# A change to a kernel

A Trainium2 kernel in raw Bass. Each change is traced through the code before it is run; then its result is given, and at the end why.

## The inputs

The reference program's inputs, by name, type and shape:

~~~text
x: float32 [625, 512]
src: int32 [20625]
dst: int32 [20625]
edge_type_2: int32 [20625]
L0_gnn_basis1: float32 [30, 512, 512]
L0_gnn_att1: float32 [2, 30]
L0_gnn_gate_w1: float32 [2, 512, 1]
L0_gnn_root1: float32 [512, 512]
L0_gnn_bias1: float32 [512]
L0_gnn_basis2: float32 [30, 512, 512]
L0_gnn_att2: float32 [2, 30]
L0_gnn_gate_w2: float32 [2, 512, 1]
L0_gnn_root2: float32 [512, 512]
L0_gnn_bias2: float32 [512]
L0_mix_W_qkv: float32 [512, 1536]
L0_mix_W_out: float32 [512, 512]
L0_mix_b_out: float32 [512]
L0_ffn_Wr: float32 [512, 8]
L0_ffn_br: float32 [8]
L0_ffn_W1: float32 [8, 512, 512]
L0_ffn_b1: float32 [8, 512]
L0_ffn_W2: float32 [8, 512, 512]
L0_ffn_b2: float32 [8, 512]
L1_gnn_W1: float32 [512, 128]
L1_gnn_b1: float32 [128]
L1_gnn_a1s: float32 [128]
L1_gnn_a1d: float32 [128]
L1_gnn_Wsk1: float32 [512, 128]
L1_gnn_bsk1: float32 [128]
L1_gnn_g1: float32 [128]
L1_gnn_be1: float32 [128]
L1_gnn_Wh1: float32 [16, 128, 512]
L1_gnn_bh1: float32 [16, 512]
L1_gnn_Wh2: float32 [16, 512, 128]
L1_gnn_bh2: float32 [16, 128]
L1_gnn_Wsk2: float32 [128, 1024]
L1_gnn_bsk2: float32 [1024]
L1_gnn_W2: float32 [128, 1024]
L1_gnn_b2: float32 [1024]
L1_gnn_a2s: float32 [1024]
L1_gnn_a2d: float32 [1024]
L1_gnn_g2: float32 [1024]
L1_gnn_be2: float32 [1024]
L1_gnn_Wsk3: float32 [1024, 512]
L1_gnn_bsk3: float32 [512]
L1_gnn_W3: float32 [1024, 512]
L1_gnn_b3: float32 [512]
L1_gnn_a3s: float32 [512]
L1_gnn_a3d: float32 [512]
L1_gnn_g3: float32 [512]
L1_gnn_be3: float32 [512]
L1_mix_Wq: float32 [512, 512]
L1_mix_Wkv: float32 [1024, 512]
L1_ffn_Wg: float32 [512, 8]
L1_ffn_W1: float32 [8, 512, 128]
L1_ffn_b1: float32 [8, 128]
L1_ffn_W2: float32 [8, 128, 512]
L1_ffn_b2: float32 [8, 512]
~~~

## The kernel

This version passes the check below. Parts that the changes do not touch are left out, as marked.

~~~python
from contextlib import ExitStack
import concourse.bass as bass
from concourse import mybir
ALU = mybir.AluOpType
ACT = mybir.ActivationFunctionType
AX_X = mybir.AxisListType.X
F32 = mybir.dt.float32
FR = mybir.dt.float32r
F16 = mybir.dt.float16
I32 = mybir.dt.int32
U32 = mybir.dt.uint32
P = 125
NT = 5
N = 625
# ... lines 15 to 20 left out
for _b in range(NT):
    _a = _b * N
    while _a < (_b + 1) * N:
        _e = min((_b + 1) * N, (_a // 512 + 1) * 512)
        PIECES.append((_b, _a, _e))
        _a = _e
# ... lines 27 to 33 stand in the diff
            if self.seen.get(id(s), 0) < v:
                self.seen[id(s)] = v
                waits.append((s, v))
        self.ops.append((waits, fn, inc))
        if inc:
# ... lines 39 to 51 stand in the diff
            if len(op) == 5:
                reg, least, n0, n, body = op
                with eng.If_lt(reg, least):
                    eng.wait_ge(self.sem, n0)
                    eng.sem_inc(self.sem, n)
# ... lines 57 to 59 left out
            waits, fn, inc = op
# ... lines 61 to 63 left out
            if inc:
                ins.then_inc(self.sem, 1)
def build(nc, A, out):
    ctx = ExitStack()
    with ctx:
        def sb(name, shape, dt=F32):
            return ctx.enter_context(nc.sbuf_tensor(name, shape, dt))
        def sem(name):
            return ctx.enter_context(nc.semaphore(name))
        PS = ctx.enter_context(nc.psum_tensor("PS", [128, 4096], F32))
        X = sb("X", [128, NT, 512])
        D0 = sb("D0", [128, NT, N])
        D1 = sb("D1", [128, NT, N])
        ident = sb("ident", [128, 128])
        iota = sb("iota", [128, N], F16)
        ones = sb("ones", [128, 128])
# ... lines 80 to 87 left out
        st = sb("st", [128, NT, 12])
        mv = sb("mv", [128, NT, 2])
        sd = sb("sd", [128, NT])
        rs = sb("rs", [128, NT])
# ... lines 92 to 94 left out
        fb1 = sb("fb1", [128, 8, 4])
        sm = sb("sm", [128, 6, NT, 8])
        smi = sb("smi", [128, NT, 8], U32)
        sc = sb("sc", [128, 10, NT])
        bh1 = sb("bh1", [128, 16, 4])
# ... lines 100 to 105 stand in the diff
        pcol = sb("pcol", [128, 1])
        icnt = sb("icnt", [1, 8], I32)
        key = sb("key", [128, NT])
        arena = (nc.sbuf_base + 63) // 64 * 64
        sb("slab", [128, 42048 + 16])
# ... lines 111 to 115 left out
        def ar(off, *dims, p=128):
            n = 1
            for d in dims:
                n *= d
            v = AR[0:p, off:off + n]
            if len(dims) == 1:
                return v
            names = "abcdefgh"[:len(dims)]
            return v.rearrange("p (%s) -> p %s" % (" ".join(names), " ".join(names)),
                               **{k: d for k, d in zip(names, dims)})
        oXN, oXT, oG, oZ, oW1, oW2, oR2, oRING, oA, oOT, oR1, oWO, oB = (
            0, 2560, 5120, 10240, 15440, 19536, 23632, 25680, 31824, 33872, 36400, 38448, 40496)
        s_pe, s_v, s_s, s_g = sem("s_pe"), sem("s_v"), sem("s_s"), sem("s_g")
        T, V, S, G = Queue(s_pe), Queue(s_v), Queue(s_s), Queue(s_g)
        Y = Queue(None)
        ve, se, ge, te, ye = nc.vector, nc.scalar, nc.gpsimd, nc.tensor, nc.sync
        all_loads = []
        def load(name, dst, src, *after):
            s = sem("d_" + name)
            def go(d=dst, r=src, s=s):
                ye.dma_start(d, r).then_inc(s, 16)
            Y(go, *after, inc=False)
            all_loads.append((s, 16))
            return (s, 16)
        slot_free = [[], [], [], []]
        slot_at = [0]
        def take():
            i = slot_at[0]
            slot_at[0] = (i + 1) % 4
            return i
        def sl(i, a, b, p=128):
            return PS[0:p, i * 1024 + a:i * 1024 + b]
        def mm(o, l, r, start, stop, *after, inc=False):
            return T(lambda: te.matmul(o, l, r, start=start, stop=stop), *after, inc=inc)
        def chain(o, pairs, *after):
            n = len(pairs)
            for i, pr in enumerate(pairs):
                t = mm(o, pr[0], pr[1], i == 0, i == n - 1, *(after if i == 0 else ()), *pr[2:], inc=(i == n - 1))
            return t
        def wide(i, pairs, *after):
            for a, b in WIDE:
                t = chain(sl(i, a, b), [(pr[0], pr[1][:, a:b], *pr[2:]) for pr in pairs], *after)
            return t
        def ts(o, i, s1, s2, op0, op1=None, *after, q=None):
            q = q or V
            e = ge if q is G else ve
            if op1 is None:
                return q(lambda: e.tensor_scalar(o, i, s1, None, op0), *after)
            return q(lambda: e.tensor_scalar(o, i, s1, s2, op0, op1), *after)
        def tt(o, a, b, op, *after, q=None):
            q = q or V
            e = ge if q is G else ve
            return q(lambda: e.tensor_tensor(o, a, b, op), *after)
        def stt(o, a, s, b, op0, op1, *after):
            return V(lambda: ve.scalar_tensor_tensor(out=o, in0=a, scalar=s, in1=b, op0=op0, op1=op1), *after)
        def ttr(o, a, b, init, op0, op1, acc, *after):
            return V(lambda: ve.tensor_tensor_reduce(out=o, in0=a, in1=b, scale=1.0, scalar=init, op0=op0, op1=op1,
                                                     accum_out=acc), *after)
        def vcopy(o, i, *after):
            return V(lambda: ve.tensor_copy(o, i), *after)
        def act(o, i, f, *after, bias=0.0, scale=1.0):
            if f == ACT.Copy:
                return S(lambda: se.activation(o, i, f, scale=scale), *after)
            return S(lambda: se.activation(o, i, f, bias=bias, scale=scale), *after)
        def evac(k, o, i, *after):
            return vcopy(o, i, *after) if k % 2 else act(o, i, ACT.Copy, *after)
        def col(v, c):
            return v[:, c * P:(c + 1) * P]
        t_x = load("x", X[0:P, :, :], A["x"].rearrange("(c p) f -> p c f", p=P))
# ... lines 185 to 195 left out
        s_ring = [sem("ring%d" % i) for i in range(3)]
# ... lines 197 to 212 left out
        for _ in range(3):
# ... lines 214 to 225 left out
        t_fb1 = load("fb1", fb1[:, :, :], A["fb1"])
        t_wg = load("wg", wg[:, :, :], A["L1_ffn_Wg"].rearrange("(k p) n -> p k n", p=128))
        t_bh1 = load("bh1", bh1[:, :, :], A["bh1"])
        t_bh2 = load("bh2", bh2[:, :], A["bh2"])
# ... lines 230 to 256 stand in the diff
                t = T(lambda k=k: te.transpose(sl(i, k * P, (k + 1) * P), src[0:P, c, (k0 + k) * 128:(k0 + k + 1) * 128],
                                               ident[0:P, 0:P]), *(list(after) + slot_free[i] + [t_id] if k == 0 else []),
                      inc=(k == nk - 1))
            t = evac(c, dstT[:, k0:k0 + nk, c * P:(c + 1) * P],
                     sl(i, 0, nk * P).rearrange("p (k n) -> p k n", k=nk), t)
            slot_free[i] = [t]
            return t
        XN = ar(oXN, NT, 512)
        XT = ar(oXT, 4, N)
        def gates(lay, c, t_in):
            i = take()
            t = chain(sl(i, 0, 2, P), [(XT[:, k, c * P:(c + 1) * P], gw[:, lay, k, :]) for k in range(4)],
                      t_in, t_gw, *slot_free[i])
# ... lines 270 to 276 stand in the diff
        def build_A(lay, *after):
            for r in range(2):
                t = ts(sm[0:120, r, 0, 0:4], dmask[0:120, r, :], att[0:120, lay, r:r + 1], None, ALU.mult, None,
                       t_att, t_dm, *after)
            for v in range(16):
                t2 = vcopy(Am[:, v, :, v].rearrange("p (r j) -> p r j", r=2),
# ... lines 283 to 287 left out
        def combos(l, tg, u, o, tA, *after):
# ... lines 289 to 291 left out
            r = mm(o, Am[:, u, :, :].rearrange("p m t -> p (m t)"), ring[:, groups.index((l, g)) % 3,
                   (t % 4) * 512:(t % 4 + 1) * 512], u == 0, u == 15, tok, tA, *(after if u == 0 else ()),
                   inc=(t % 4 == 3))
# ... lines 295 to 311 left out
        NS = len(SEGS)
# ... lines 313 to 329 left out
        slot_free[cs0] = slot_free[cs1] = [t_fl]
# ... lines 331 to 340 left out
        def units(n):
            for _ in range(n):
                u = unit[0]
                if u == 256:
                    return
                l, tg, q = u // 128, u % 128 // 16, u % 16
                tk = combos(l, tg, q, CB, unit[2], *unit[1])
                if q == 15:
                    unit[1] = combo_out(l, tg, CB, tk)
                unit[0] += 1
                if unit[0] == 128:
                    unit[2] = build_A(1, tk)
# ... lines 353 to 364 left out
        for g, (u, v) in enumerate(SEGS):
            first, last = g % 3 == 0, g % 3 == 2 or g == NS - 1
# ... lines 367 to 373 left out
            for b in range(NT):
                def block_mm(b=b, g=g, u=u, v=v):
                    with te.If_ne(regs[b], 0):
                        for t in range(u, v):
                            o = oh[g % 2 * 8 + t - u]
                            for blk, p0, p1 in PIECES:
                                if blk == b:
                                    te.matmul(PS[0:P, p0:p1], ar(o + 320, 320, p=P).bitcast(F16)[:, b * P:(b + 1) * P],
                                              ar(o, 320, p=P).bitcast(F16)[:, p0 - b * N:p1 - b * N],
                                              start=False, stop=False, skip_group_check=True)
                T(block_mm, t_oh[g], inc=False)
            x = T(lambda: te.matmul(PS[0:P, 0:512], zer[0:P, 0:P], zer[0:P, :], start=False, stop=True,
# ... lines 386 to 391 stand in the diff
                                 *([d0_tok[b], d1_tok[b]] if g > 2 else [])))
                for b in range(NT):
                    k = km[:, b, :]
                    a = act(k, k, ACT.Identity, kt[b], t_nm, bias=nmagic[0:P, :])
# ... lines 396 to 398 left out
                    if g <= 2:
                        d0_tok[b] = c
                        d1_tok[b] = G(lambda b=b, k=k: ge.tensor_copy(D1[0:P, b, :], k), a)
                    else:
                        d0_tok[b] = tt(D0[0:P, b, :], D0[0:P, b, :], kk[:, b, :], ALU.add, c, d0_tok[b], q=G)
# ... lines 404 to 410 stand in the diff
        t_D = [d0_tok, d1_tok]
        for i in range(4):
            slot_free[i] = list(t_flush) + list(t_cbs)
        t_adj_end = list(t_flush) + list(d0_tok) + list(d1_tok) + list(t_cbs)
        Wqkv = ar(oRING, 4, 1536)
        t_wqkv = load("wqkv", Wqkv, A["L0_mix_W_qkv"].rearrange("(k p) n -> p k n", p=128), *ring_done)
        R1 = ar(oR2, 4, 512)
        t_r1 = load("r1", R1, A["L0_gnn_root1"].rearrange("(k p) n -> p k n", p=128))
        def phi(o, i, tmpb, t, *after):
# ... lines 420 to 426 stand in the diff
            KS = ar(okv + 512, 4, 128)
            kr = ar(okr, NT, 512)
            vr = ar(okr + 2560, NT, 4, 130)
            tz = G(lambda: ge.memset(KV, 0.0), *after)
            t1 = G(lambda: ge.memset(vr[0:P, :, :, 128:129], 1.0), *after)
            tq, tkv = [], []
            tfree = [[], []]
            for m in range(4):
                i = take()
                t = wide(i, [(Wq[:, k, m * 128:(m + 1) * 128], XT[:, k, :]) for k in range(4)], t_w, *t_in, *slot_free[i])
                t = phi(qT[:, m, :], sl(i, 0, N), tb[m % 2], t, *after, *tfree[m % 2])
# ... lines 438 to 443 stand in the diff
                    t = chain(sl(i, 512 * j, 512 * j + 512, P), [(XT[:, k, c * P:(c + 1) * P], Wx(k)) for k in range(4)],
                              *slot_free[i])
                b = act(vr[0:P, c, :, 0:128], sl(i, 512, 1024, P).rearrange("p (m e) -> p m e", m=4), ACT.Copy, t, *after,
                        scale=vscale)
                a = phi(kr[0:P, c, :], sl(i, 0, 512, P), tb[c % 2][0:P, 0:512], t, *after, *tfree[c % 2])
# ... lines 449 to 454 stand in the diff
                    i = take()
                o = sl(i, m % 2 * 512, m % 2 * 512 + 129)
                t = chain(o, [(kr[0:P, c, m * 128:(m + 1) * 128], vr[0:P, c, m, 0:129]) for c in range(NT)],
                          t1, *tkv, *slot_free[i])
                a = vcopy(KV[0:64, m, 0:64], o[0:64, 0:64], t, tz)
                b = vcopy(KV[64:128, m, 64:128], o[64:128, 64:128], t, tz)
                d = ts(KS[:, m, :], bmask[:, :], o[:, 128:129], None, ALU.mult, None, t, t_bm)
# ... lines 462 to 468 stand in the diff
            r_ = []
            for r in range(2):
                o = GX[0:P, r, c, :, :, :].rearrange("p v j t -> p j v t")
                i = src[0:P, c, :].rearrange("p (j v t) -> p j v t", j=4, v=8)
                r_.append(ts(o, i, gate[0:P, c, r:r + 1], None, ALU.mult, None, t_g, *after))
            return r_
        def z_mul(t_gx, *after):
            D = (D0, D1)
            tz = []
            for r in range(2):
                for kc in range(4):
# ... lines 480 to 483 left out
                    t = evac(kc, ZT[:, r, kc, :], sl(i, 0, N), t, *after)
                    slot_free[i] = [t]
                    tz.append(t)
            return tz
        t_gx = []
# ... lines 489 to 497 stand in the diff
            i, j = take(), take()
            wide(i, [(KV[:, m, :], qT[:, m, :])], *tkv, *tq, *slot_free[i])
            t = wide(j, [(KS[:, m, :], qT[:, m, :])], *slot_free[j])
            a = ts(tb[m % 2], sl(j, 0, N), 1e-6, None, ALU.add, None, t, *tfree[0], *tfree[1])
# ... lines 502 to 508 left out
        for c in range(NT):
            i = take()
            cs = slice(c * P, (c + 1) * P)
# ... lines 512 to 525 left out
        t_l2, t_x1 = [], []
        for c in range(NT):
            i = take()
            cs = slice(c * P, (c + 1) * P)
# ... lines 530 to 551 left out
        C, MN = D0, D1
        t_c = []
        for b in range(NT):
            t = tt(C[0:P, b, :], D0[0:P, b, :], D1[0:P, b, :], ALU.add, *t_z2, q=G)
# ... lines 556 to 562 stand in the diff
            L = sl(i, 0, 40, P).rearrange("p (c e) -> p c e", e=8)
            for c in range(NT):
                pairs = [(XT[:, k, c * P:(c + 1) * P], wx[:, k, :]) for k in range(4)]
# ... lines 566 to 592 left out
        for c in range(NT):
            t = T(lambda c=c, i=i: te.transpose(sl(i, c * 128, c * 128 + P, 8), gm[:, c, :], ident[0:P, 0:P]), tg, *slot_free[i],
                  inc=(c == NT - 1))
        t_gmT = vcopy(gmT.rearrange("p (c n) -> p c n", c=NT),
                      sl(i, 0, 640, 8).rearrange("p (c n) -> p c n", c=NT)[:, :, 0:P], t, *t_l2)
        slot_free[i] = [t_gmT]
        t_acc = [None] * NT
# ... lines 600 to 605 left out
        M = sm[0:P, 5, :, :]
# ... lines 607 to 609 left out
        t2 = chain(sl(i, 512, 520, 1), [(ones[0:P, 0:1], M[:, c, :]) for c in range(NT)])
        t_cnt = vcopy(icnt[:, :], sl(i, 512, 520, 1), t2)
        t = tt(sm[0:P, 0, :, :], sl(i, 0, 40, P).rearrange("p (c e) -> p c e", e=8), M, ALU.mult, t)
        slot_free[i] = [t]
# ... lines 614 to 625 left out
        slot_free[i] = [t_kr]
# ... lines 627 to 683 left out
        def back(pq, yq, t_in):
            for c in range(NT):
                for w, y in enumerate((ysh, ysl)):
                    t = T(lambda c=c, y=y, w=w: te.matmul(
                        PS[0:P, 512 * c:512 * c + 512], PTx[pq][:, c * P:(c + 1) * P], y[yq][:, :],
                        start=False, stop=False, skip_group_check=True), *t_in,
                        inc=(c == NT - 1 and w == 1))
# ... lines 691 to 693 left out
        nreg = {q: ctx.enter_context(e.register("rows_%d" % k)) for k, (q, e) in enumerate(((T, te), (V, ve), (S, se)))}
# ... lines 695 to 699 left out
        for e in range(8):
# ... lines 701 to 706 left out
                t_xs = gather((e + 1) % 2, tS)
            tr = relu(e, 0, th)
            tw, ty = down(e, 0, q, tr)
# ... lines 710 to 718 stand in the diff
                a = gather(2, tS2)
                a = up(e, 2, 1, a)
# ... lines 721 to 726 stand in the diff
            if e + 4 < 8:
                load_expert(e + 4)
        tb_ = back(1, 1, t_back)
        for c in range(NT):
            t_acc[c] = stt(X[0:P, c, :], PS[0:P, 512 * c:512 * c + 512], sm[0:P, 3, c, 0:1], X[0:P, c, :], ALU.mult, ALU.add,
                           tb_, t_acc[c])
# ... lines 733 to 756 stand in the diff
        def load_heads(g):
            s = g % 4
            a = ar(oWH + 2048 * s, 2, 512)
            b = ar(oWH + 2048 * s + 1024, 2, 4, 128)
            def go1(g=g, a=a, s=s):
                ye.dma_start(a, A["L1_gnn_Wh1"][2 * g:2 * g + 2].rearrange("h p n -> p h n")).then_inc(s_wh[s], 16)
            Y(go1, *wh_free[s], inc=False)
            for j in range(2):
                def go2(g=g, b=b, s=s, j=j):
# ... lines 766 to 778 stand in the diff
            cs = slice(c * P, (c + 1) * P)
            for m in range(4):
                mm(sl(i, m * 128, (m + 1) * 128, P), qT[:, m, cs], KV[:, m, :], True, True, *tkv, *tq, *slot_free[i])
# ... lines 782 to 788 stand in the diff
            a = tt(z.rearrange("p (h e) -> p h e", h=8), sl(i, 0, 512, P).rearrange("p (h e) -> p h e", h=8),
                   sm[0:P, 1, c, :].unsqueeze(2).to_broadcast([P, 8, 64]), ALU.mult, b, *tfree[0], *tfree[1])
            slot_free[i] = [a]
# ... lines 792 to 879 stand in the diff
        bb2 = ar(oXN, 1024, p=2)
        t_bb2 = [load("bb2a", bb2[0:1, :], A["L1_gnn_b2"].rearrange("(a n) -> a n", a=1), *t_x1T, t_agg1),
                 load("bb2b", bb2[1:2, :], A["L1_gnn_bsk2"].rearrange("(a n) -> a n", a=1), *t_x1T, t_agg1)]
# ... lines 883 to 888 stand in the diff
        def head_att(h, th):
            w = wh[h // 2]
            i = take()
            t = wide(i, [(w[1][:, h % 2, k, :], HM[h % 2][:, k, :]) for k in range(4)], *th, *slot_free[i])
# ... lines 893 to 901 left out
        for h in range(16):
# ... lines 903 to 915 left out
            if h == 0:
                t_ac = V(lambda: ve.tensor_copy(acc, sg[0]), a)
            else:
                t_ac = tt(acc, acc, sg[h % 2], ALU.add, a, t_ac, q=V)
            sg_free[h % 2] = [t_ac]
# ... lines 921 to 944 stand in the diff
            cs = slice(c * P, (c + 1) * P)
            for j in range(2):
# ... lines 947 to 959 stand in the diff
            for k0 in (0, 4):
# ... lines 961 to 999 stand in the diff
        t = V(lambda: ve.reciprocal(sc[0:P, 1, :], sc[0:P, 0, :]), t)
        t = tt(sm[0:P, 4, :, 0:2], top, sc[0:P, 1, :].unsqueeze(2).to_broadcast([P, NT, 2]), ALU.mult, t)
        dg = ar(oG, 2, NT, P, p=P)
        TP = [ar(oG + 1250 + 625 * i, 625) for i in range(2)]
        tt_ = []
        for j in range(2):
            for c in range(NT):
                td = ts(dg[:, j, c, :], ident[0:P, 0:P], sm[0:P, 4, c, j:j + 1], None, ALU.mult, None, t, t_agg3)
            i = take()
            for c in range(NT):
                for a, b in ([(c * P, (c + 1) * P)] if c < 4 else [(500, 512), (512, 625)]):
                    x = mm(sl(i, a, b), ones[0:P, :], dg[:, j, c, a - c * P:b - c * P], True, True, td, *slot_free[i],
                           inc=(b == N))
# ... lines 1013 to 1031 left out
        s_out = sem("s_out")
        for c in range(NT):
# ... lines 1034 to 1038 left out
            def go(c=c):
                ye.dma_start(out[c * P:(c + 1) * P, :], X[0:P, c, :]).then_inc(s_out, 16)
# ... lines 1041 to 1098 left out
~~~

## The check

Each version is built for the chip and then run in the instruction-level simulator with its race detector on. The run must end, and the outputs must be finite and agree with the reference within bounds. A version can fail by a data race, a semaphore race, a deadlock, NaN or inf, wrong values, a read of memory that it has not written, or a refusal by the build. The simulator fills memory that was never written with NaN and refuses most reads of bytes that still belong to an earlier tile. The race detector takes semaphore waits and drains, with what follows from them, as order. Queue order serves between TensorE's matmuls and transposes, except in the row-tile case below; on another engine it does not order a compute instruction's write after an earlier compute instruction's read, whatever the distance. It also counts as data races, when nothing orders them, two engines on one PSUM bank and 32-partition quadrant, reads included; two matmuls from different row tiles of one tiling mode into one bank and quadrant; and two Pool instructions in which different Q7 cores both read or both write the same 16 partitions, the cores being counted from each operand's start partition. A wait on an engine's compute instruction covers its earlier compute instructions. Most reads of SBUF or PSUM bytes last written under another tensor's name are refused, padding included.

## Change 1, to the kernel above

~~~diff
--- before.py
+++ after.py
@@ -27,7 +27,7 @@
 WIDE = ((0, 512), (512, N))
 class Queue:
     def __init__(self, sem):
-        self.sem, self.n, self.ops, self.seen = sem, 0, [], {}
+        self.sem, self.n, self.ops, self.seen, self.open = sem, 0, [], {}, []
     def __call__(self, fn, *after, inc=True):
         waits = []
         for s, v in after:
@@ -39,13 +39,11 @@
             self.n += 1
         return (self.sem, self.n)
     def begin(self, reg, least):
-        self.kept = dict(self.seen)
-        self.outer = self.ops
+        self.open.append((reg, least, self.n, self.ops, dict(self.seen)))
         self.ops = []
-        self.cond = (reg, least, self.n)
     def end(self):
-        reg, least, n0 = self.cond
-        body, self.ops, self.seen = self.ops, self.outer, self.kept
+        reg, least, n0, outer, seen = self.open.pop()
+        body, self.ops, self.seen = self.ops, outer, seen
         self.ops.append((reg, least, n0, self.n - n0, body))
     def run(self, eng, ops=None):
         for op in self.ops if ops is None else ops:
@@ -100,6 +98,8 @@
         bh2 = sb("bh2", [128, 16])
         eb1 = sb("eb1", [128, 8])
         nmagic = sb("nmagic", [128, 1])
+        eps = sb("eps", [128, 1])
+        wa = sb("wa", [128, 2, 8])
         flags = sb("flags", [1, len(SEGS), NT])
         iflags = sb("iflags", [1, len(SEGS), NT], I32)
         tri = sb("tri", [128, P])
@@ -230,27 +230,39 @@
         t_eb1 = load("eb1", eb1[:, :], A["eb1"])
         t_ones = G(lambda: ge.memset(ones[:, :], 1.0))
         t_nm = G(lambda: ge.memset(nmagic[:, :], -MAGIC))
+        t_eps = G(lambda: ge.memset(eps[:, :], 1e-5))
         t_twos = G(lambda: ge.memset(twos[:, :], 2.0))
         t_zer = G(lambda: ge.memset(zer[:, :], 0.0))
         Am = ar(oA, 2, 4, 16, 16, p=120) if False else AR[0:120, oA:oA + 2048].rearrange(
             "p (v m t) -> p v m t", v=16, m=8)
         t_am0 = G(lambda: ge.memset(AR[0:120, oA:oA + 2048], 0.0))
-        def ln_rows(src, dst, F, *after, then=None):
+        def ln_stats(src, F, c, *after):
             n = max(1, F // 512)
             w = min(F, 512)
+            for j in range(n):
+                t = V(lambda c=c, j=j: ve.bn_stats(st[0:P, c, 6 * j:6 * j + 6], src[0:P, c, j * w:(j + 1) * w]),
+                      *(after if j == 0 else ()))
+            t = V(lambda c=c: ve.bn_aggr(mv[0:P, c, :], st[0:P, c, 0:6 * n]), t)
+            return act(sd[0:P, c:c + 1], mv[0:P, c, 1:2], ACT.Sqrt, t, t_eps, bias=eps[0:P, :])
+        def ln_scale(src, dst, c, t):
+            t = V(lambda c=c: ve.reciprocal(rs[0:P, c:c + 1], sd[0:P, c:c + 1]), t)
+            return ts(dst[0:P, c, :], src[0:P, c, :], mv[0:P, c, 0:1], rs[0:P, c:c + 1], ALU.subtract, ALU.mult, t)
+        def ln_rows(src, dst, F, per):
+            outs = []
+            t = None
             for c in range(NT):
-                for j in range(n):
-                    t = V(lambda c=c, j=j: ve.bn_stats(st[0:P, c, 6 * j:6 * j + 6], src[0:P, c, j * w:(j + 1) * w]), *after)
-            for c in range(NT):
-                t2 = V(lambda c=c: ve.bn_aggr(mv[0:P, c, :], st[0:P, c, 0:6 * n]), t)
-            t3 = ts(sd[0:P, :], mv[0:P, :, 1], 1e-5, None, ALU.add, None, t2)
-            t4 = act(sd[0:P, :], sd[0:P, :], ACT.Sqrt, t3)
-            t5 = V(lambda: ve.reciprocal(rs[0:P, :], sd[0:P, :]), t4)
-            outs = []
-            for c in range(NT):
-                outs.append(ts(dst[0:P, c, :], src[0:P, c, :], mv[0:P, c, 0:1], rs[0:P, c:c + 1],
-                               ALU.subtract, ALU.mult, t5))
-            return outs
+                n = ln_stats(src, F, c, *per[c])
+                if c:
+                    outs.append(ln_scale(src, dst, c - 1, t))
+                t = n
+            return outs + [ln_scale(src, dst, NT - 1, t)]
+        def ln_affine_lrelu(y, F, g, be, c, *after):
+            t = ln_stats(y, F, c, *after)
+            t = V(lambda c=c: ve.reciprocal(rs[0:P, c:c + 1], sd[0:P, c:c + 1]), t)
+            v = y[0:P, c, :]
+            t = stt(v, v, mv[0:P, c, 0:1], g[0][0:P, :], ALU.subtract, ALU.mult, t, g[1])
+            t = stt(v, v, rs[0:P, c:c + 1], be[0][0:P, :], ALU.mult, ALU.add, t, be[1])
+            return stt(v, v, 0.2, v, ALU.mult, ALU.max, t)
         def transposes(src, c, nk, dstT, *after, k0=0):
             i = take()
             for k in range(nk):
@@ -270,7 +282,7 @@
             t = act(gate[0:P, c, :], sl(i, 0, 2, P), ACT.Sigmoid, t)
             slot_free[i] = [t]
             return t
-        t_xn = ln_rows(X, XN, 512, t_x)
+        t_xn = ln_rows(X, XN, 512, [[t_x]] * NT)
         t_xt = [transposes(XN, c, 4, XT, t_xn[c]) for c in range(NT)]
         t_gate = [gates(0, c, t_xt[c]) for c in range(NT)]
         base = sc[0:120, 0:2, 0:4]
@@ -386,6 +398,7 @@
                                     skip_group_check=True))
             seg_done[g % 2] = [x]
             if last:
+                units(3)
                 t_flush, kt = [], []
                 for b in range(NT):
                     kt.append(ts(km[:, b, :], PS[0:P, b * N:(b + 1) * N], 1.0 / KEY, MAGIC, ALU.mult, ALU.add, x, t_fl,
@@ -404,7 +417,7 @@
                         d1_tok[b] = tt(D1[0:P, b, :], D1[0:P, b, :], k, ALU.add, a, d1_tok[b], q=G)
             if g + 2 < NS:
                 t_oh[g + 2] = one_hots(g + 2)
-            units(28 if last else 2)
+            units(25 if last else 2)
         units(256)
         t_cb2 = unit[1][0]
         t_cbs = unit[1]
@@ -420,7 +433,7 @@
             a = ts(tmpb, i, 0.0, None, ALU.min, None, t, *after)
             b = act(tmpb, tmpb, ACT.Exp, a)
             return stt(o, i, 0.0, tmpb, ALU.max, ALU.add, b)
-        def mix(Wq, Wk, Wv, vscale, oq, ot, okv, okr, t_w, t_in, *after):
+        def mix(got, Wq, Wk, Wv, vscale, oq, ot, okv, okr, t_w, t_in, *after):
             qT = ar(oq, 4, N)
             tb = [ar(ot + 625 * i, 625) for i in range(2)]
             KV = ar(okv, 4, 128)
@@ -438,6 +451,7 @@
                 tfree[m % 2] = [t]
                 slot_free[i] = [t]
                 tq.append(t)
+                yield
             for c in range(NT):
                 i = take()
                 for j, Wx in enumerate((Wk, Wv)):
@@ -449,6 +463,7 @@
                 tfree[c % 2] = [a]
                 slot_free[i] = [a, b]
                 tkv += [a, b]
+                yield
             tb_ = []
             for m in range(4):
                 if m % 2 == 0:
@@ -462,7 +477,8 @@
                 tb_ += [a, b, d]
                 if m % 2:
                     slot_free[i] = [d]
-            return qT, KV, KS, tq, tb_, tb, tfree
+                    yield
+            got += [qT, KV, KS, tq, tb_, tb, tfree]
         GX = ar(oG, 2, NT, 8, 4, 16)
         ZT = ar(oZ, 2, 4, N)
         def gx_rows(src, c, t_g, *after):
@@ -489,9 +505,11 @@
         for c in range(NT):
             t_gx += gx_rows(XN, c, t_gate[c], *t_adj_end)
         t_z = z_mul(t_gx, *t_adj_end)
-        qT, KV, KS, tq, tkv, tb, tfree = mix(
-            Wqkv[:, :, 0:512], lambda k: Wqkv[:, k, 512:1024], lambda k: Wqkv[:, k, 1024:1536], 1.0,
-            oOT, oOT + 2500, oA, 5060, t_wqkv, t_xt, *t_z, *t_adj_end)
+        got = []
+        for _ in mix(got, Wqkv[:, :, 0:512], lambda k: Wqkv[:, k, 512:1024], lambda k: Wqkv[:, k, 1024:1536], 1.0,
+                     oOT, oOT + 2500, oA, 5060, t_wqkv, t_xt, *t_z, *t_adj_end):
+            pass
+        qT, KV, KS, tq, tkv, tb, tfree = got
         OT = ar(oOT + 3750, 4, N)
         t_ot = []
         for m in range(4):
@@ -556,7 +574,7 @@
             bs = slice(b * P, (b + 1) * P)
             t = tt(C[0:P, b, bs], C[0:P, b, bs], ident[0:P, 0:P], ALU.add, t, t_id, q=G)
             t_c.append(ts(MN[0:P, b, :], C[0:P, b, :], 0.0, BIG, ALU.is_equal, ALU.mult, t))
-        t_xn = ln_rows(X, XN, 512, *t_x1, *t_l2)
+        t_xn = ln_rows(X, XN, 512, [[a, b] for a, b in zip(t_x1, t_l2)])
         t_xt = [transposes(XN, c, 4, XT, t_xn[c], *t_l2) for c in range(NT)]
         def softmax8(wx, t_wx, br, *after):
             i = take()
@@ -710,9 +728,10 @@
             if e:
                 tb_ = back((e - 1) % 2, (e - 1) % 2, t_back)
             t_back = (tP, ty)
+            for qq, en in ((T, te), (V, ve), (S, se)):
+                qq(lambda en=en, r=nreg[qq], e=e: en.reg_load(r, icnt[0:1, e:e + 1]), t_cnt, inc=False)
             for j in range(128, N, 128):
-                for qq, en in ((T, te), (V, ve), (S, se)):
-                    qq(lambda en=en, r=nreg[qq], e=e: en.reg_load(r, icnt[0:1, e:e + 1]), t_cnt, inc=False)
+                for qq in (T, V, S):
                     qq.begin(nreg[qq], j + 1)
                 tS2 = sel(2, e, j)
                 tP2 = selT(2, e, j)
@@ -721,6 +740,7 @@
                 a = relu(e, 1, a)
                 tw, ty2 = down(e, 1, (q + 1) % 2, a)
                 tb_ = back(2, (q + 1) % 2, (tP2, ty2))
+            for j in range(128, N, 128):
                 for qq in (T, V, S):
                     qq.end()
             exp_free[e % 4] = [tw]
@@ -733,24 +753,10 @@
         for i in range(4):
             slot_free[i] = [t_acc[-1], *g_free, *h_free, *y_free]
         t_ffn = tb_
-        oWH, oW1C, oSG, oXA, oBV, oPT, oHM = 31824, 40016, 40016, 41284, 15440, 22112, oRING
-        WC = ar(oW1C, 4, 256)
-        Wq1 = ar(oRING, 4, 512)
-        Wkv1 = ar(oRING + 2048, 4, 1024)
-        t_mq = load("mq", Wq1, A["WqT"].rearrange("(k p) n -> p k n", p=128), t_ffn)
-        t_mkv = load("mkv", Wkv1, A["WkvT"].rearrange("(k p) n -> p k n", p=128), t_ffn)
-        t_wc1 = load("wc1", WC[:, :, 0:128], A["L1_gnn_W1"].rearrange("(k p) n -> p k n", p=128), *t_l2, t_gmT, t_ffn)
-        t_wc2 = load("wc2", WC[:, :, 128:256], A["L1_gnn_Wsk1"].rearrange("(k p) n -> p k n", p=128), *t_l2, t_gmT, t_ffn)
-        bv, t_bv = {}, {}
-        o_ = oBV
-        for nm, F in (("a1s", 128), ("a1d", 128), ("g1", 128), ("be1", 128), ("a2s", 1024), ("a2d", 1024), ("g2", 1024),
-                      ("be2", 1024), ("a3s", 512), ("a3d", 512), ("g3", 512), ("be3", 512)):
-            bv[nm] = ar(o_, F, p=P)
-            t_bv[nm] = load(nm, bv[nm], A["L1_gnn_" + nm].rearrange("(a n) -> a n", a=1).to_broadcast([P, F]), t_ffn)
-            o_ += F
-        bb1 = ar(41912, 128, p=2)
-        t_bb1 = [load("bb1a", bb1[0:1, :], A["L1_gnn_b1"].rearrange("(a n) -> a n", a=1), t_ffn),
-                 load("bb1b", bb1[1:2, :], A["L1_gnn_bsk1"].rearrange("(a n) -> a n", a=1), t_ffn)]
+        oWH, oW1C, oSG, oXA, oBV, oPT, oHM, oTM, oE = 31824, 40016, 40016, 41284, 15440, 22112, oRING, 25300, 28425
+        WC = ar(oW1C, 2, 4, 128)
+        Wq1 = ar(oWH + 2048, 4, 512)
+        Wkv1 = ar(oWH + 4096, 4, 1024)
         s_wh = [sem("wh%d" % i) for i in range(4)]
         wh_free = [list(t_l2) + [t_cb2]] * 4
         wh = []
@@ -766,13 +772,113 @@
                     ye.dma_start(b[:, j, :, :], A["L1_gnn_Wh2"][2 * g + j].rearrange("(k p) n -> p k n", p=128)).then_inc(s_wh[s], 16)
                 Y(go2, inc=False)
             wh.append((a, b, (s_wh[s], 48 * (g // 4 + 1))))
-        for g in range(4):
-            load_heads(g)
-        t_xn = ln_rows(X, XN, 512, *t_acc, *t_xt)
+        t_mq = load("mq", Wq1, A["WqT"].rearrange("(k p) n -> p k n", p=128), *t_l2, t_cb2)
+        t_mkv = load("mkv", Wkv1, A["WkvT"].rearrange("(k p) n -> p k n", p=128), *t_l2, t_cb2)
+        load_heads(0)
+        t_wc1 = load("wc1", WC[:, 0, :, :], A["L1_gnn_W1"].rearrange("(k p) n -> p k n", p=128), *t_l2, t_gmT, t_ffn)
+        t_wc2 = load("wc2", WC[:, 1, :, :], A["L1_gnn_Wsk1"].rearrange("(k p) n -> p k n", p=128), *t_l2, t_gmT, t_ffn)
+        bv, t_bv = {}, {}
+        o_ = oBV
+        for nm, F in (("a1s", 128), ("a1d", 128), ("g1", 128), ("be1", 128), ("a2s", 1024), ("a2d", 1024), ("g2", 1024),
+                      ("be2", 1024), ("a3s", 512), ("a3d", 512), ("g3", 512), ("be3", 512)):
+            bv[nm] = ar(o_, F)
+            t_bv[nm] = load(nm, bv[nm], A["L1_gnn_" + nm].rearrange("(a n) -> a n", a=1).to_broadcast([128, F]), t_ffn)
+            o_ += F
+        bb1 = ar(41912, 128, p=2)
+        t_bb1 = [load("bb1a", bb1[0:1, :], A["L1_gnn_b1"].rearrange("(a n) -> a n", a=1), t_ffn),
+                 load("bb1b", bb1[1:2, :], A["L1_gnn_bsk1"].rearrange("(a n) -> a n", a=1), t_ffn)]
+        t_xn = ln_rows(X, XN, 512, [[a, t_ffn] for a in t_acc])
         t_xt = [transposes(XN, c, 4, XT, t_xn[c], t_ffn) for c in range(NT)]
-        qT, KV, KS, tq, tkv, tb, tfree = mix(
-            Wq1, lambda k: Wkv1[:, k, 0:512], lambda k: Wkv1[:, k, 512:1024], 1.0 / N,
-            oG, oG + 2500, oG + 3750, oZ, t_mq, t_xt + [t_mkv], t_ffn)
+        PT = ar(oPT, NT, N)
+        tM = ar(oTM, NT, N)
+        E = ar(oE, NT, N)
+        wab = [None, ar(oPT, 4, 128), ar(31552, 1, 128), ar(oSG, 8, 128)]
+        def score_weights(l, Wk, K, scr, t_w, *after):
+            t = None
+            for k in range(K):
+                for j, a in enumerate(("a%ds" % l, "a%dd" % l)):
+                    t = ttr(scr, Wk(k), bv[a], 0.0, ALU.mult, ALU.add, wa[:, j, k:k + 1], *t_w, t_bv[a], *after,
+                            *([t] if t else []))
+            for k in range(K):
+                t2 = ts(wab[l][:, k, :], ones[:, :], wa[:, 0, k:k + 1], None, ALU.mult, None, t, t_ones, *after)
+            return t2
+        def scores(l, xT, K, t_wa, *after):
+            i, j = take(), take()
+            t = wide(i, [(wab[l][:, k, :], xT[:, k, :]) for k in range(K)], t_wa, *after, *slot_free[i])
+            for c in range(NT):
+                t2 = chain(sl(j, c, c + 1, P), [(xT[:, k, c * P:(c + 1) * P], wa[:, 1, k:k + 1]) for k in range(K)],
+                           *slot_free[j])
+            for c in range(NT):
+                m = ttr(tM[0:P, c, :], sl(i, 0, N, P), MN[0:P, c, :], -3e38, ALU.add, ALU.max, sc[0:P, 2, c:c + 1], t,
+                        t_c[c], *after)
+            slot_free[i] = [m]
+            d = vcopy(sc[0:P, 1, :], sl(j, 0, NT, P), t2)
+            slot_free[j] = [d]
+            m = tt(sc[0:P, 3, :], sc[0:P, 2, :], sc[0:P, 1, :], ALU.add, m, d)
+            m = stt(sc[0:P, 4, :], sc[0:P, 3, :], 0.2, sc[0:P, 3, :], ALU.mult, ALU.max, m)
+            m = tt(sc[0:P, 5, :], sc[0:P, 1, :], sc[0:P, 4, :], ALU.subtract, m)
+            m = stt(sc[0:P, 6, :], sc[0:P, 1, :], 0.2, sc[0:P, 4, :], ALU.mult, ALU.subtract, m)
+            return m, t
+        def numerators(c, t):
+            a = act(E[0:P, c, :], tM[0:P, c, :], ACT.Exp, t, bias=sc[0:P, 5, c:c + 1])
+            b = act(tM[0:P, c, :], tM[0:P, c, :], ACT.Exp, bias=sc[0:P, 6, c:c + 1], scale=0.2)
+            x = tt(E[0:P, c, :], E[0:P, c, :], tM[0:P, c, :], ALU.max, a, b)
+            x = ttr(E[0:P, c, :], E[0:P, c, :], C[0:P, c, :], 0.0, ALU.mult, ALU.add, sc[0:P, 7, c:c + 1], x)
+            x = V(lambda c=c: ve.reciprocal(sc[0:P, 8, c:c + 1], sc[0:P, 7, c:c + 1]), x)
+            return ts(tM[0:P, c, 0:P], ident[0:P, 0:P], sc[0:P, 8, c:c + 1], None, ALU.mult, None, x)
+        def coefs(c, x, t_s):
+            i = take()
+            for s in range(NT):
+                y = mm(sl(i, s * 128, s * 128 + P, P), E[0:P, c, s * P:(s + 1) * P], tM[0:P, c, 0:P], True, True, x,
+                       *slot_free[i], inc=(s == NT - 1))
+            y = evac(c, PT[0:P, :, c * P:(c + 1) * P],
+                     sl(i, 0, 640, P).rearrange("p (s d) -> p s d", s=NT)[:, :, 0:P], y, t_s)
+            slot_free[i] = [y]
+            return y
+        h1r = ar(oXN, NT, 128)
+        x1r = ar(oXN + 640, NT, 128)
+        x1T = ar(oXN + 1280, 1, N)
+        acc = ar(oXN + 1920, 625)
+        got = []
+        steps = mix(got, Wq1, lambda k: Wkv1[:, k, 0:512], lambda k: Wkv1[:, k, 512:1024], 1.0 / N,
+                    oG, oG + 2500, oG + 3750, oZ, t_mq, t_xt + [t_mkv], t_ffn)
+        t_wa = score_weights(1, lambda k: WC[:, 0, k, :], 4, E[:, 0, 0:128], [t_wc1], t_ffn)
+        t_sc, t_s = scores(1, XT, 4, t_wa, t_ffn, *t_xt)
+        t_h, t_nm = [], []
+        for c in range(NT):
+            i = take()
+            t = chain(sl(i, 0, 128, P), [(XT[:, k, c * P:(c + 1) * P], WC[:, 0, k, :]) for k in range(4)], t_wc1, *t_xt,
+                      *slot_free[i])
+            t = act(h1r[0:P, c, :], sl(i, 0, 128, P), ACT.Copy, t, *t_xt)
+            slot_free[i] = [t]
+            t_h.append(t)
+        for c in range(NT):
+            t_nm.append(numerators(c, t_sc))
+            if c < 4:
+                next(steps)
+        t_pt = []
+        for c in range(NT):
+            t_pt.append(coefs(c, t_nm[c], t_s))
+            next(steps)
+        t_mw = slot_free[(slot_at[0] + 3) % 4]
+        for q in range(1, 4):
+            wh_free[q] = list(t_mw)
+            load_heads(q)
+        tl = []
+        for c in range(NT):
+            i = take()
+            cs = slice(c * P, (c + 1) * P)
+            t = chain(sl(i, 0, 128, P), [(PT[0:P, s, cs], h1r[0:P, s, :]) for s in range(NT)]
+                      + [(XT[:, k, cs], WC[:, 1, k, :]) for k in range(4)] + [(ones[0:2, 0:P], bb1)],
+                      *t_pt, *t_h, t_wc2, *t_bb1, *slot_free[i])
+            t_agg1 = t
+            t = act(x1r[0:P, c, :], sl(i, 0, 128, P), ACT.Copy, t)
+            slot_free[i] = [t]
+            tl.append(ln_affine_lrelu(x1r, 128, (bv["g1"], t_bv["g1"]), (bv["be1"], t_bv["be1"]), c, t))
+        for _ in steps:
+            pass
+        qT, KV, KS, tq, tkv, tb, tfree = got
+        t_x1T = [transposes(x1r, c, 1, x1T, tl[c]) for c in range(NT)]
         t_xm = []
         for c in range(NT):
             i = take()
@@ -782,7 +888,6 @@
             for m in range(4):
                 t = mm(sl(i, 512 + 2 * m, 514 + 2 * m, P), qT[:, m, cs],
                        KS[:, m, :].rearrange("p (h e) -> p h e", h=2)[:, :, 0], True, True, inc=(m == 3))
-            d = sc[0:P, 0:2, :].rearrange("p a b -> p (a b)")[:, 0:8]
             a = ts(sm[0:P, 0, c, :], sl(i, 512, 520, P), 1e-6, None, ALU.add, None, t)
             b = V(lambda c=c: ve.reciprocal(sm[0:P, 1, c, :], sm[0:P, 0, c, :]), a)
             z = tb[c % 2][0:P, 0:512]
@@ -792,88 +897,6 @@
             t = stt(X[0:P, c, :], z, float(N), X[0:P, c, :], ALU.mult, ALU.add, a, *t_xn)
             tfree[c % 2] = [t]
             t_xm.append(t)
-        t_mix = t
-        PT = ar(oPT, NT, N)
-        tM = ar(oHM, NT, N)
-        e1 = [ar(oHM + 3136 + 625 * i, 625, p=P) for i in range(2)]
-        e2 = [ar(oHM + 3136 + 1250 + 625 * i, 625, p=P) for i in range(2)]
-        def attention(h, F, a_s, a_d, scr, t_h, *after):
-            t = None
-            for c in range(NT):
-                t = ttr(scr, h[0:P, c, :], a_s[0], 0.0, ALU.mult, ALU.add, sc[0:P, 0, c:c + 1], t_h[c], a_s[1], *after,
-                        *([t] if t else []))
-                t = ttr(scr, h[0:P, c, :], a_d[0], 0.0, ALU.mult, ALU.add, sc[0:P, 1, c:c + 1], a_d[1], t)
-            dg = ar(oPT, NT, P, p=P)
-            for c in range(NT):
-                td = ts(dg[:, c, :], ident[0:P, 0:P], sc[0:P, 0, c:c + 1], None, ALU.mult, None, t, *after)
-            i = take()
-            for c in range(NT):
-                for a, b in ([(c * P, (c + 1) * P)] if c < 4 else [(500, 512), (512, 625)]):
-                    ts_ = mm(sl(i, a, b, P), ones[0:P, 0:P], dg[:, c, a - c * P:b - c * P], True, True, td, *slot_free[i],
-                             inc=(b == N))
-            for c in range(NT):
-                t = ttr(tM[0:P, c, :], sl(i, 0, N, P), MN[0:P, c, :], -3e38, ALU.add, ALU.max, sc[0:P, 2, c:c + 1], ts_,
-                        t_c[c], *after)
-            slot_free[i] = [t]
-            t = tt(sc[0:P, 3, :], sc[0:P, 2, :], sc[0:P, 1, :], ALU.add, t)
-            t = stt(sc[0:P, 4, :], sc[0:P, 3, :], 0.2, sc[0:P, 3, :], ALU.mult, ALU.max, t)
-            t = tt(sc[0:P, 5, :], sc[0:P, 1, :], sc[0:P, 4, :], ALU.subtract, t)
-            t = stt(sc[0:P, 6, :], sc[0:P, 1, :], 0.2, sc[0:P, 4, :], ALU.mult, ALU.subtract, t)
-            free = [[], []]
-            outs = []
-            for c in range(NT):
-                h2 = c % 2
-                a = act(e1[h2], tM[0:P, c, :], ACT.Exp, t, *free[h2], *after, bias=sc[0:P, 5, c:c + 1])
-                b = act(e2[h2], tM[0:P, c, :], ACT.Exp, bias=sc[0:P, 6, c:c + 1], scale=0.2)
-                x = tt(e1[h2], e1[h2], e2[h2], ALU.max, a, b)
-                x = ttr(e1[h2], e1[h2], C[0:P, c, :], 0.0, ALU.mult, ALU.add, sc[0:P, 7, c:c + 1], x)
-                x = V(lambda c=c: ve.reciprocal(sc[0:P, 8, c:c + 1], sc[0:P, 7, c:c + 1]), x)
-                dd = e2[h2][:, 0:P]
-                x = ts(dd, ident[0:P, 0:P], sc[0:P, 8, c:c + 1], None, ALU.mult, None, x)
-                i = take()
-                for s in range(NT):
-                    y = mm(sl(i, s * 128, s * 128 + P, P), e1[h2][:, s * P:(s + 1) * P], dd, True, True, x, *slot_free[i],
-                           inc=(s == NT - 1))
-                free[h2] = [y]
-                y = evac(c, PT[0:P, :, c * P:(c + 1) * P],
-                         sl(i, 0, 640, P).rearrange("p (s d) -> p s d", s=NT)[:, :, 0:P], y, ts_)
-                slot_free[i] = [y]
-                outs.append(y)
-            return outs
-        def affine_lrelu(y, F, g, be, tin):
-            outs = []
-            for c in range(NT):
-                t = tt(y[0:P, c, :], y[0:P, c, :], g[0], ALU.mult, tin[c], g[1], q=G)
-                t = tt(y[0:P, c, :], y[0:P, c, :], be[0], ALU.add, t, be[1], q=G)
-                outs.append(stt(y[0:P, c, :], y[0:P, c, :], 0.2, y[0:P, c, :], ALU.mult, ALU.max, t))
-            return outs
-        h1r = ar(oXN, NT, 128)
-        x1r = ar(oXN + 640, NT, 128)
-        x1T = ar(oXN + 1280, 1, N)
-        acc = ar(oXN + 1920, 625)
-        t_h = []
-        for c in range(NT):
-            i = take()
-            t = chain(sl(i, 0, 128, P), [(XT[:, k, c * P:(c + 1) * P], WC[:, k, 0:128]) for k in range(4)], t_wc1, *t_xt,
-                      *slot_free[i])
-            t = evac(c, h1r[0:P, c, :], sl(i, 0, 128, P), t, *t_xt)
-            slot_free[i] = [t]
-            t_h.append(t)
-        t_pt = attention(h1r, 128, (bv["a1s"], t_bv["a1s"]), (bv["a1d"], t_bv["a1d"]), e1[0][:, 0:128], t_h, t_mix)
-        tl = []
-        for c in range(NT):
-            i = take()
-            cs = slice(c * P, (c + 1) * P)
-            t = chain(sl(i, 0, 128, P), [(PT[0:P, s, cs], h1r[0:P, s, :]) for s in range(NT)]
-                      + [(XT[:, k, cs], WC[:, k, 128:256]) for k in range(4)] + [(ones[0:2, 0:P], bb1)],
-                      *t_pt, t_wc2, *t_bb1, *slot_free[i])
-            t_agg1 = t
-            t = evac(c, x1r[0:P, c, :], sl(i, 0, 128, P), t)
-            slot_free[i] = [t]
-            tl.append(t)
-        tl = ln_rows(x1r, x1r, 128, *tl)
-        tl = affine_lrelu(x1r, 128, (bv["g1"], t_bv["g1"]), (bv["be1"], t_bv["be1"]), tl)
-        t_x1T = [transposes(x1r, c, 1, x1T, tl[c]) for c in range(NT)]
         W2C = ar(oXT, 2048)
         t_w2c = [load("w2c", W2C[:, 0:1024], A["L1_gnn_W2"], t_agg1),
                  load("w2d", W2C[:, 1024:2048], A["L1_gnn_Wsk2"], t_agg1)]
@@ -883,6 +906,7 @@
         HM = [ar(oHM, 4, N), ar(oHM + 2500, 4, N)]
         sg = [ar(oSG + 640 * i, 625) for i in range(2)]
         hm_free = [list(t_pt), list(t_pt)]
+        t_wa = score_weights(2, lambda k: W2C[:, 0:1024], 1, ar(oZ, 1024), t_w2c, *t_xm, *t_pt)
         sg_free = [[t_agg1], [t_agg1]]
         t_ac = None
         tm_done = []
@@ -921,24 +945,27 @@
         x1a = ar(oXA, N)
         t_xa = stt(x1a, acc, 1.0 / 16.0, x1T[:, 0, :], ALU.mult, ALU.mult, t_ac)
         t_head = hm_free[1]
-        W3C = ar(oWH, 8, 1024)
-        t_w3 = [load("w3c", W3C[:, :, 0:512], A["L1_gnn_W3"].rearrange("(k p) n -> p k n", p=128), *t_head),
-                load("w3d", W3C[:, :, 512:1024], A["L1_gnn_Wsk3"].rearrange("(k p) n -> p k n", p=128), *t_head)]
+        W3C = ar(oWH, 2, 8, 512)
+        t_w3 = [load("w3c", W3C[:, 0, :, :], A["L1_gnn_W3"].rearrange("(k p) n -> p k n", p=128), *t_head),
+                load("w3d", W3C[:, 1, :, :], A["L1_gnn_Wsk3"].rearrange("(k p) n -> p k n", p=128), *t_head)]
         bb3 = ar(oXN + 1280, 512, p=2)
+        h2r = ar(oG, NT, 1024)
+        x2r = ar(oZ, NT, 1024)
+        t_sc, t_s = scores(2, x1a.unsqueeze(1), 1, t_wa, t_xa, *t_head)
         t_bb3 = [load("bb3a", bb3[0:1, :], A["L1_gnn_b3"].rearrange("(a n) -> a n", a=1), t_xa),
                  load("bb3b", bb3[1:2, :], A["L1_gnn_bsk3"].rearrange("(a n) -> a n", a=1), t_xa)]
-        h2r = ar(oG, NT, 1024)
-        t_h = []
+        t_h, t_nm = [], []
         for c in range(NT):
             i = take()
             for j in range(2):
                 t = chain(sl(i, 512 * j, 512 * j + 512, P), [(x1a[:, c * P:(c + 1) * P], W2C[:, 512 * j:512 * j + 512])],
                           t_xa, *t_w2c, *slot_free[i])
-            t = evac(c, h2r[0:P, c, :], sl(i, 0, 1024, P), t, *t_xm)
+            t_nm.append(numerators(c, t_sc))
+            t = act(h2r[0:P, c, :], sl(i, 0, 1024, P), ACT.Copy, t, *t_xm)
             slot_free[i] = [t]
             t_h.append(t)
-        x2r = ar(oZ, NT, 1024)
-        t_pt = attention(h2r, 1024, (bv["a2s"], t_bv["a2s"]), (bv["a2d"], t_bv["a2d"]), x2r[0:P, 0, :], t_h, *t_head, *tkv)
+        t_pt = [coefs(c, t_nm[c], t_s) for c in range(NT)]
+        t_wa = score_weights(3, lambda k: W3C[:, 0, k, :], 8, E[:, 0, 0:512], t_w3, *t_pt, *sg_free[0], *sg_free[1])
         tl = []
         for c in range(NT):
             i = take()
@@ -947,13 +974,11 @@
                 js = slice(512 * j, 512 * j + 512)
                 t = chain(sl(i, 512 * j, 512 * j + 512, P), [(PT[0:P, s, cs], h2r[0:P, s, js]) for s in range(NT)]
                           + [(x1a[:, cs], W2C[:, 1024 + 512 * j:1536 + 512 * j]), (ones[0:2, 0:P], bb2[:, js])],
-                          *t_pt, *t_bb2, *slot_free[i])
+                          *t_pt, *t_h, *t_bb2, *slot_free[i])
             t_agg2 = t
-            t = evac(c, x2r[0:P, c, :], sl(i, 0, 1024, P), t, *t_pt)
+            t = act(x2r[0:P, c, :], sl(i, 0, 1024, P), ACT.Copy, t, *t_xm)
             slot_free[i] = [t]
-            tl.append(t)
-        tl = ln_rows(x2r, x2r, 1024, *tl)
-        tl = affine_lrelu(x2r, 1024, (bv["g2"], t_bv["g2"]), (bv["be2"], t_bv["be2"]), tl)
+            tl.append(ln_affine_lrelu(x2r, 1024, (bv["g2"], t_bv["g2"]), (bv["be2"], t_bv["be2"]), c, t))
         x2T = ar(oG, 8, N)
         t_x2T = []
         for c in range(NT):
@@ -961,39 +986,43 @@
                 t_x2T.append(transposes(x2r, c, 4, x2T, tl[c], t_agg2, k0=k0))
         h3r = ar(oZ, NT, 512)
         x3r = ar(oZ + 2560, NT, 512)
-        t_h = []
-        for c in range(NT):
-            i = take()
-            t = chain(sl(i, 0, 512, P), [(x2T[:, k, c * P:(c + 1) * P], W3C[:, k, 0:512]) for k in range(8)], *t_w3, *t_x2T,
+        t_sc, t_s = scores(3, x2T, 8, t_wa, *t_x2T, t_agg2)
+        t_h, t_nm = [], []
+        for c in range(NT):
+            i = take()
+            t = chain(sl(i, 0, 512, P), [(x2T[:, k, c * P:(c + 1) * P], W3C[:, 0, k, :]) for k in range(8)], *t_w3, *t_x2T,
                       *slot_free[i])
-            t = evac(c, h3r[0:P, c, :], sl(i, 0, 512, P), t, *t_x2T)
+            t_h3 = t
+            t_nm.append(numerators(c, t_sc))
+            t = act(h3r[0:P, c, :], sl(i, 0, 512, P), ACT.Copy, t, *t_x2T)
             slot_free[i] = [t]
             t_h.append(t)
-        t_pt = attention(h3r, 512, (bv["a3s"], t_bv["a3s"]), (bv["a3d"], t_bv["a3d"]), x3r[0:P, 0, :], t_h, t_agg2)
-        tl = []
+        t_pt = [coefs(c, t_nm[c], t_s) for c in range(NT)]
+        EW1 = ar(oRING, 4, 8, 128)
+        EW2 = ar(oWH, 8, 512)
+        t_ew = [load("ew1_%d" % k, EW1[:, k, :, :], A["L1_ffn_W1"][:, k * 128:(k + 1) * 128, :].rearrange("e p f -> p e f"),
+                     *t_pt) for k in range(4)]
+        t_ew2 = load("ew2", EW2, A["L1_ffn_W2"].rearrange("e p n -> p e n"), t_h3, t_wa)
+        eb2 = ar(oXT, 512, p=8)
+        t_eb2 = load("eb2", eb2, A["L1_ffn_b2"], t_agg2)
+        XT = ar(oBV, 4, N)
+        t_x3, t_xn, t_xt = [], [], []
         for c in range(NT):
             i = take()
             cs = slice(c * P, (c + 1) * P)
             t = chain(sl(i, 0, 512, P), [(PT[0:P, s, cs], h3r[0:P, s, :]) for s in range(NT)]
-                      + [(x2T[:, k, cs], W3C[:, k, 512:1024]) for k in range(8)] + [(ones[0:2, 0:P], bb3)],
-                      *t_pt, *t_bb3, *slot_free[i])
+                      + [(x2T[:, k, cs], W3C[:, 1, k, :]) for k in range(8)] + [(ones[0:2, 0:P], bb3)],
+                      *t_pt, *t_h, *t_bb3, *slot_free[i])
             t_agg3 = t
-            t = evac(c, x3r[0:P, c, :], sl(i, 0, 512, P), t, *t_pt)
+            t = act(x3r[0:P, c, :], sl(i, 0, 512, P), ACT.Copy, t, *t_x2T)
             slot_free[i] = [t]
-            tl.append(t)
-        EW1 = ar(oWH, 4, 8, 128)
-        EW2 = ar(oWH + 4096, 8, 512)
-        t_ew = [load("ew1_%d" % k, EW1[:, k, :, :], A["L1_ffn_W1"][:, k * 128:(k + 1) * 128, :].rearrange("e p f -> p e f"), t_agg3)
-                for k in range(4)]
-        t_ew2 = load("ew2", EW2, A["L1_ffn_W2"].rearrange("e p n -> p e n"), t_agg3)
-        eb2 = ar(oXT, 512, p=8)
-        t_eb2 = load("eb2", eb2, A["L1_ffn_b2"], t_agg3)
-        tl = ln_rows(x3r, x3r, 512, *tl)
-        tl = affine_lrelu(x3r, 512, (bv["g3"], t_bv["g3"]), (bv["be3"], t_bv["be3"]), tl)
-        t_x3 = [tt(X[0:P, c, :], X[0:P, c, :], x3r[0:P, c, :], ALU.add, tl[c], *t_xm) for c in range(NT)]
-        t_xn = ln_rows(X, XN, 512, *t_x3, t_agg3)
-        XT = ar(oBV, 4, N)
-        t_xt = [transposes(XN, c, 4, XT, t_xn[c], *tl) for c in range(NT)]
+            if c:
+                t_xt.append(transposes(XN, c - 1, 4, XT, t_xn[c - 1], t_wa))
+            t = ln_affine_lrelu(x3r, 512, (bv["g3"], t_bv["g3"]), (bv["be3"], t_bv["be3"]), c, t)
+            t_x3.append(tt(X[0:P, c, :], X[0:P, c, :], x3r[0:P, c, :], ALU.add, t, *t_xm))
+            t = ln_stats(X, 512, c, t_x3[c])
+            t_xn.append(ln_scale(X, XN, c, t))
+        t_xt.append(transposes(XN, 4, 4, XT, t_xn[4], t_wa))
         t = softmax8(wg, t_wg, None)
         top = sm[0:P, 3, :, 0:2]
         t = tt(sc[0:P, 0, :], sm[0:P, 3, :, 0], sm[0:P, 3, :, 1], ALU.add, t)
~~~

### Trace

1. Hunks in order.
- Queue: a stack `self.open` replaces the single saved context.
- New SBUF tensors `eps` [128,1] and `wa` [128,2,8].
- LN is split into `ln_stats`, `ln_scale`, `ln_rows`, `ln_affine_lrelu` (`st`, `mv`, `sd`, `rs`).
- `units(3)` now comes before the flush and 25 after it.
- `mix` becomes a generator filling `got`.
- The layer-0 call sites are adapted.
- The expert loop gets one `reg_load` per queue and nested conditionals.
- Slab layout: `WC`, `Wq1`, `Wkv1`, `bv` on 128 partitions, `oTM`=25300, `oE`=28425.
- `attention` becomes `score_weights`, `scores`, `numerators`, `coefs`.
- Layers 1 to 3 are reordered around them; `EW1`, `EW2` and the final LN move.

2. Queue nesting. For j=128, 256, 384, 512 `begin` pushes four records, each holding `self.n` and the outer ops. The four `end` calls pop in reverse, and each appends `(reg, least, n0, self.n - n0, body)` to its parent. If the count is below 129, the outer skip does `wait_ge(n0)` and adds the total of all four bodies, so the totals match. `seen` is restored at each level. The else branch is left out. The register is loaded before the first `begin`, with `t_cnt`, and is not rewritten inside. Closed.

3. LN hazards. `bn_stats` for j=1 has no token, but j=0's wait precedes it on the same queue. `bn_aggr` waits on the last `bn_stats` token, which covers earlier VectorE reads of `mv`. Sqrt waits for `bn_aggr` and `t_eps`; `reciprocal` waits for Sqrt. Is `rs[c]` rewritten while an earlier `ts` reads it? The reciprocal's wait goes through ScalarE to a later VectorE token, which covers that read. `sd[c]` is covered in the same way. F=1024 gives n=2, so 12 columns fit `st`. `ln_affine_lrelu` passes a token between each in-place step. Closed.

4. Units. 3+25 = 28, as before. Combos already run between segments while the accumulation is open, so they already avoid its banks; `x` keeps its token for `kt`. The lines that define CB are left out.

5. `mix` steps. Yields: 4 (q), 5 (k/v), 2 (KV), in all 11. The `numerators` loop takes 4 and the `coefs` loop takes 5, and `for _ in steps` drains the rest before `got` is unpacked. After the ninth step `slot_free[(slot_at[0] + 3) % 4]` is the slot of k/v block 4, `[a, b]`. Both wait on its matmul, so reads of `Wq1` and `Wkv1` are finished before heads 1 to 3 overwrite 33872..40016. Closed.

6. Slab places. `Wq1` is 33872..35920, `Wkv1` 35920..40016, head slot 0 31824..33872: disjoint. Their loads wait only on `t_l2` and `t_cb2`, which are also the tokens of the old head loads, but those stood behind `t_ffn` waits on the sync queue. Whether the FFN uses 31824..40016 is decided by lines left out; it stays undetermined. `bv`: 15440+6656 = 22096, below 22112. PT ends at 25237, tM is 25300..28425, E 28425..31550, `wab[2]` 31552..31680: disjoint among themselves.

7. `score_weights(1)`: `scr`, `WC[:, 0, k, :]` and `bv` are all [128,128], and each `ttr` carries the previous token, so rewriting `scr` is ordered. `wab[1]` is written after all of `wa` is done. `bv` now covers 128 partitions, so no unwritten row is read. `wa` is F32; `ones` (F32) is already multiplied both with `sm` and with slab views, so the matmul's operand pairing is not new in kind. Closed.

8. `scores(1)`. `wide` writes 128 partitions of slot i in banks of 512 and 113 columns. The second matmul group writes [125,1] columns of slot j, each complete before the next start. `ttr` reads slot i, its only PSUM input, and waits on `t`, `t_c[c]` and `after`. `sc` row 2 is complete at the last token, which `tt(sc[0:P, 3, :] ...)` waits on. Closed.

9. `numerators(c, t)`, c=0, called with `t_sc`:
`a = act(E[0:P, c, :], tM[0:P, c, :], ACT.Exp, t, bias=...)` reads tM[0:125, 0, 0:625] on ScalarE.
`b = act(tM[0:P, c, :], tM[0:P, c, :], ACT.Exp, bias=sc[0:P, 6, c:c + 1], scale=0.2)` writes the same 625 words on ScalarE. Does anything order b's write after a's read? `b` passes no positional token, so `waits` is an empty list. The queue builds waits only from `after`; nothing printed adds one on its own semaphore. The removed code wrote b to `e2[h2]`, another buffer, so the missing token did no harm there.

10. Could `a` be covered otherwise? No ScalarE op stands between a and b, since both are emitted in consecutive lines. The next wait touching them is VectorE's `tt(... ALU.max, a, b)`, after both. ScalarE is a strict FIFO according to the Trainium skill's TensorE page, but that is issue order. The VectorE page's measurement that its DRAIN does not make same-engine read-after-write safe also includes a ScalarE case; it does not state the write-after-read case. The check does: queue order on an engine other than TensorE does not order a compute instruction's write after an earlier compute instruction's read, whatever the distance. So a's read and b's write on tM[0] are unordered. The same pair recurs for c=2 and c=4, and in layers 2 and 3: 15 pairs. Run lines 61 to 63 are left out, but the code elsewhere spells out such waits, for example the `[t] if t else []` chain.

11. The rest of `numerators`: tM[c, 0:P] is rewritten with the diagonal after a token chain from `tt`, so it is ordered. `coefs`: PT at 22112 overlaps `wab[1]`, and evac waits on `t_s`, the `wide` token. Layer 2: tM and E overlap HM (25680..30680); `scores` waits on `t_head`. Layer 3: `scr` in E waits on `*t_pt`, and tM's rewrite waits on `t_agg2`. These close.

12. Weighing. The one undetermined access (step 6) depends on unseen lines. The a/b pair in step 9 is on a printed path that every run executes, with no wait between a full-row read and an in-place write. In address order the values would likely come out right, so the forecast is a detector report rather than wrong numbers: a data race on tM at the first `numerators` call of layer 1.

Verdict before the run: it fails with a data race (chance of passing: 7 in 100).

### Result

The version failed with a data race.

~~~text
RaceCondition: Single-core race (core 0)
WRITE(AR_49) without proper synchronization with prior op READ(AR_49) which is PE instruction #2921, but this WRITE is only synchronized with PE instructions through #2907.
Prior Instruction I-8237 :  PE Matmult out=[dt.float32@PS_set:[[4096, 125], [1, 512]]] in=[dt.float32@AR_49_set+1280:[[42048, 2], [1, 512]], dt.float32@ones_set:[[128, 2], [1, 125]]] start_tensor_calc=False stop_tensor_calc=True tile_size=(32, 128) tile_position=(0, 0)  update:S[s_pe]++1
Current Instruction I-10972 : DVE TensorScalarPtr wait:S[s_v]>=1498 out=[dt.float32@AR_49_set+1024:[[42048, 125], [1, 512]]] in=[dt.float32@X_set+1024:[[2560, 125], [1, 512]], dt.float32@mv_set+4:[[10, 125], [1, 1]], dt.float32@rs_set+2:[[5, 125], [1, 1]]] op0=AluOpType.subtract reverse0=False op1=AluOpType.mult reverse1=False apply_transpose=False is_tensor_scalar_addr=False is_scalar_tensor_tensor=False is_tensor_tensor_scan=False negate_second_output=False  update:S[s_v]++1
  Fil
~~~

## Trying a fix

The write is `ln_scale(X, XN, c, t)` at c=2: slab words 1024..1536 from X+1024. The prior read, PE #2921, is the `bb3` matmul on 1280..1792 that ends block 3's chain. VectorE is covered only through #2907, which fits block 1's transposes; fourteen matmuls follow up to #2921. The message is cut at "Fil". The removed `ln_rows(..., t_agg3)` normalised after every aggregation. Calling `ln_scale` inside the block loop lets XN[2], then XN[3], overwrite `bb3` before blocks 3 and 4 have used it. A wait on those chains would serialise the new loop, so `bb3` needs a place that outlives them. Words 2048..2560 are written only as XN[4], after block 4's chain. Their earlier tenant `acc` is finished at `t_xa`, which the `bb3` loads already await.

~~~diff
--- before.py
+++ after.py
@@ -949,5 +949,5 @@
         t_w3 = [load("w3c", W3C[:, 0, :, :], A["L1_gnn_W3"].rearrange("(k p) n -> p k n", p=128), *t_head),
                 load("w3d", W3C[:, 1, :, :], A["L1_gnn_Wsk3"].rearrange("(k p) n -> p k n", p=128), *t_head)]
-        bb3 = ar(oXN + 1280, 512, p=2)
+        bb3 = ar(oXN + 2048, 512, p=2)
         h2r = ar(oG, NT, 1024)
         x2r = ar(oZ, NT, 1024)
~~~

XN[0] to XN[3] end at 2048, below the moved bias. XN[4] follows block 4's bias matmul through its ScalarE copy and the VectorE chain, so no reader is overtaken. No space is added. The run had already passed the `numerators` pairs of the trace's step 9 without a report. The main risk is the last FFN: `EW1` now lies at `oRING`, and left-out lines may place buffers there or need a wait. Chance of passing: 73 in 100.

The patched version passed the check.

The patched version passed, and it was not run on a chip. The pass confirms the new place and closes the forecast's doubt about left-out buffers for the check. The patch cures the fault and gives up no overlap. The cause's "would serialise the new loop" is false: block 4's chain stands behind the transposes that wait for XN[2], so such a wait would deadlock. By the printed lines the words from `oXT + 2048`, past `W2C`, look free as well; that place was not run, and left-out lines could use it.

## Why change 1 failed

The deciding rule is in the message: a write needs synchronisation with another engine's earlier read of the same bytes. Before the change, `t_agg3`, the token of the last block's chain, held back the whole normalisation. A chip would be harmed: `transposes(XN, c - 1, ...)` makes TensorE wait for block 2's overwrite before block 4's chain, so the code orders that bias read after it and the values are wrong.

The trace in hindsight. The forecast was right, but by a wrong cause. Steps 9, 10 and 12 decided it on `tM` in `numerators`. Step 12's "a data race on tM at the first `numerators` call of layer 1" is false: the reported race is `XN` block 2 against `bb3`. The patched version keeps the a/b pair unchanged, so that pair does not fail the check. Step 10's "are unordered" therefore does not lead to a report by the check. No printed line orders the pair.

Step 10's "recurs for c=2 and c=4" is incomplete: it recurs for c=1 to 4, as its own 15 pairs need.

Step 6 never placed `bb3`, and step 11 never followed the moved `ln_scale`. The pass closes step 6's doubt about the early `Wq1` loads for the check.

To carry over. When a normalisation that writes a reused slab region moves into a loop whose later trips still read small operands there, compare each trip's written words with every such operand and look for the wait on the last reader that the old order supplied.
